# A change to a kernel

A Trainium2 kernel in raw Bass. Each change is traced through the code before it is run; then its result is given, and at the end why.

## The inputs

From the reference program:

~~~python
kernel_name = 'mk_flamingo_gated_d2_seqx_r8_e8e5f8'
~~~

The reference program's inputs, by name, type and shape:

~~~text
x: float32 [16, 64, 128]
ctx_1024: float32 [16, 64, 128]
mask_BxS2_ff1: float32 [16, 64]
g_xattn: float32 [2]
g_ffn: float32 [2]
L0_xattn_Wk: float32 [128, 128]
L0_xattn_bk: float32 [128]
L0_xattn_Wq: float32 [128, 128]
L0_xattn_bq: float32 [128]
L0_xattn_Wv: float32 [128, 128]
L0_xattn_bv: float32 [128]
L0_xattn_W1: float32 [128, 512]
L0_xattn_b1: float32 [512]
L0_xattn_W2: float32 [512, 128]
L0_xattn_b2: float32 [128]
L0_ffn_qweights: int32 [6, 128, 128]
L0_ffn_scales: float32 [6, 128, 8]
L0_ffn_biases: float32 [6, 128]
L0_ffn_lora_a: float32 [6, 32, 128]
L0_ffn_lora_b: float32 [6, 128, 32]
L0_ffn_ln_gamma: float32 [3, 128]
L0_ffn_ln_beta: float32 [3, 128]
L1_xattn_wq: float32 [128, 128]
L1_xattn_wk: float32 [128, 128]
L1_xattn_wv: float32 [128, 128]
L1_xattn_ln_gamma: float32 [128]
L1_xattn_ln_beta: float32 [128]
L1_xattn_dense_w: float32 [128, 128]
L1_xattn_dense_b: float32 [128]
L1_ffn_gate_w: float32 [8, 128]
L1_ffn_w1_stacked: float32 [8, 128, 704]
L1_ffn_w2_stacked: float32 [8, 352, 128]
~~~

## The kernel

This version passes the check below. Parts that the changes do not touch are left out, as marked.

~~~python
from contextlib import ExitStack
import concourse.bass as bass
from concourse import mybir
ALU = mybir.AluOpType
ACT = mybir.ActivationFunctionType
AX = mybir.AxisListType
F32 = mybir.dt.float32
BF16 = mybir.dt.bfloat16
I32 = mybir.dt.int32
U32 = mybir.dt.uint32
D = 128
S = 64
T = 8
HT = 4
HALF = 512
NH = 16
HD = 8
E = 8
INTER = 352
KC = [(0, 128), (128, 128), (256, 96)]
NEG = -1.0e30
R_BK, R_BQ, R_BV, R_B1, R_FB, R_FG, R_FBETA, R_LG, R_LB, R_GATE, R_MASK, R_END = 0, 1, 2, 3, 7, 13, 16, 19, 20, 21, 29, 37
KV_BANK = (5, 6, 7, 5)
def kv_batches(hf, g):
    return [8 * hf + 2 * m + g % 2 for m in (range(3), [3])[g // 2]]
def down_chain(hf):
    ffn = [(n, hf, i) for i in range(3) for n in ("y", "yT", "z")]
# ... lines 28 to 57 stand in the diff
    with ExitStack() as ctx:
        def sb(name, shape, dt=F32):
            return ctx.enter_context(nc.sbuf_tensor(name, shape, dt))
        def sem(name):
            return ctx.enter_context(nc.semaphore(name))
        ps = ctx.enter_context(nc.psum_tensor("ps", [128, 8, 512], F32))
        X = sb("X", [128, T, D])
        CX = sb("CX", [128, T, D])
        PR = sb("PR", [R_END, 128])
        PC = sb("PC", [128, R_END])
        wkqv = sb("wkqv", [128, 3, D])
        w1_sb = sb("w1_sb", [128, 4, D])
        w2_sb = sb("w2_sb", [128, 4, D])
        rows = sb("rows", [1, 8, D])
        bcast = sb("bcast", [128, 2, D])
# ... lines 73 to 78 left out
        wqkv1 = sb("wqkv1", [128, 3, D])
        dw_sb = sb("dw_sb", [128, D])
        ew1 = sb("ew1", [128, 2, 2 * INTER])
        ew2 = sb("ew2", [128, 2, 3, D])
        ident = sb("ident", [128, 128])
        identb = sb("identb", [128, 128], BF16)
        causal = sb("causal", [128, 8, S], BF16)
        hm = sb("hm", [128, NH])
        hmT = sb("hmT", [NH, 128])
        blk = sb("blk", [128, NH, HD])
        par = sb("par", [128, NH, HD])
        pairsel = sb("pairsel", [128, 4])
        neghalf = sb("neghalf", [128, HT])
        ones = sb("ones", [1, 128])
        iota8 = sb("iota8", [128, 8])
        XN = sb("XN", [128, T, D])
        XT = sb("XT", [128, 2, HALF])
# ... lines 96 to 102 stand in the diff
        mx = sb("mx", [128, 2, NH])
        sm = sb("sm", [128, 2, NH])
        rc = sb("rc", [128, 2, NH])
        rT = sb("rT", [NH, 2, 128])
        o0 = sb("o0", [128, 2, 2, S])
        o1 = sb("o1", [128, 2, 2, S])
        o2 = sb("o2", [128, 2, 2, S])
        AT = sb("AT", [128, 2, HALF])
        hE = P[0:64].rearrange("p a h s -> p (a h s)").rearrange("p (f n e) -> p f n e", f=2, e=HD)
# ... lines 112 to 117 left out
        YN = sb("YN", [128, T, D])
        gT = AT
        kp = sb("kp", [128, T, D])
        vx = sb("vx", [128, T, 132])
        kvx = sb("kvx", [128, 16, 144])
        zz = sb("zz", [128, 4, 2, NH])
        AO = CX
        kn, vn = AO, YN
        bst = sb("bst", [128, HT, 6])
        NLN = len(LN_SMALL)
# ... lines 128 to 132 left out
        topi = sb("topi", [128, T, 8], U32)
        topf = sb("topf", [128, T, 8])
        dl = sb("dl", [128, T])
        el = sb("el", [128, T])
        den = sb("den", [128, T])
        tw = sb("tw", [128, T, 2])
# ... lines 139 to 152 stand in the diff
            "params", "ctxT", "v", "x1T", "k", "q", "lbT", "weT", "k1", "v1", "kv", "scores", "probsT", "heads",
            "recT", "up", "down", "x2T", "y", "yT", "z", "x3T", "q1", "q1T", "att", "hE", "attT", "dense",
# ... lines 155 to 172 stand in the diff
                     (R_FB, 6, fbias), (R_FG, 3, ln_g), (R_FBETA, 3, ln_b), (R_LG, 1, row(lg1)),
                     (R_LB, 1, row(lb1)), (R_GATE, 8, gate_w), (R_MASK, 8, mask.rearrange("(t b) s -> t (b s)", b=2))]
# ... lines 175 to 201 stand in the diff
            sp.dma_start(gts[:, 2:4], g_ffn.partition_broadcast(128)).then_inc(ld["gates"], 16)
            def load_expert(e, slot):
                sp.dma_start(ew1[:, slot, :], w1s[e]).then_inc(ld_e[slot], 16)
                w2e = w2s[e]
                sp.dma_start(ew2[:, slot, 0:2, :], w2e[0:256, :].rearrange("(c p) d -> p c d", p=128)).then_inc(ld_e[slot], 16)
                sp.dma_start(ew2[0:96, slot, 2, :], w2e[256:352, :]).then_inc(ld_e[slot], 16)
            load_expert(0, 0)
            load_expert(1, 1)
            with sp.Fori(1, E // 2) as i:
                for slot in range(2):
                    sp.wait_ge(F["oe"], 2 * i + slot - 1)
                    load_expert(2 * i + slot, slot)
            with sp.Fori(0, E // 2) as i:
                for slot in range(2):
                    sp.wait_ge(F["oe"], 2 * i + slot + E - 1)
                    load_expert(2 * i + slot, slot)
            ov = out.rearrange("(t b) s d -> (b s) t d", b=2)
            for hf in range(2):
                sp.wait_ge(M["oe_read"], E * (hf + 1))
                sp.dma_start(ov[:, HT * hf:HT * hf + HT, :], X[:, HT * hf:HT * hf + HT, :]).then_inc(stored, 16)
            sp.wait_ge(stored, 32)
        @block.gpsimd
        def _(pool):
            g = nc.gpsimd
            n = [0]
            def link(ins):
# ... lines 228 to 270 stand in the diff
                for t in range(HT):
                    last = pe.transpose(ps[:, bank, 128 * t:128 * t + 128], src[:, t, :], ident[:])
                last.then_inc(out_sem, 1)
            def tiles(t, hf):
                return t[:, HT * hf:HT * hf + HT, :]
            def tokens_out(bank, srcT, weights, bias_row=None, extra=()):
                for t in range(HT):
# ... lines 278 to 281 left out
                    for k, (l, r) in enumerate(pairs):
                        last = pe.matmul(o, l, r, start=(k == 0), stop=(k == len(pairs) - 1))
                return last
            def params():
                pe.wait_ge(pool_step, 2)
                pe.wait_ge(ld["pr"], 16 * 11)
# ... lines 288 to 295 stand in the diff
                pe.wait_ge(M["x1T_sb"], hf + 1)
                if hf == 1:
                    pe.wait_ge(M["vm_sb"], 3)
                pe.matmul(ps[:, (1, 6)[hf], :], wkqv[:, 0, :], XT[:, hf, :], start=True, stop=True).then_inc(F["k"], 1)
                pe.matmul(ps[:, (2, 7)[hf], :], wkqv[:, 1, :], XT[:, hf, :], start=True, stop=True).then_inc(F["q"], 1)
            def ctxT(hf):
                pe.wait_ge(ld["ctx"], 16)
# ... lines 303 to 308 stand in the diff
                    src = CT[:, c // 2, (4 * (c % 2) + b) * S:(4 * (c % 2) + b) * S + S]
                    for dup in range(2):
                        last = pe.matmul(ps[64 * dup:64 * dup + 64, (5, 6, 7, 3)[c], 128 * b:128 * b + 128], src,
                                         wkqv[:, 2, :], start=True, stop=True)
                last.then_inc(F["v"], 1)
            def weights():
                pe.wait_ge(ld["q"], 64)
                pe.wait_ge(M["k_sb"], 2)
                for n in range(6):
                    last = pe.transpose(ps[0:32, 5 + n // 4, 128 * (n % 4):128 * (n % 4) + 128], lb_sb[:, n, :], ident[:])
                last.then_inc(F["lbT"], 1)
                pe.wait_ge(M["lbT_sb"], 1)
                pe.wait_ge(M["wdq_sb"], 1)
                for n in range(6):
                    o = ps[:, 5 + n // 4, 128 * (n % 4):128 * (n % 4) + 128]
                    pe.matmul(o, wdq[:, n, :], ident[:], start=True, stop=False)
                    last = pe.matmul(o, la_sb[:, n, :], lbT[:, n, :], start=False, stop=True)
                last.then_inc(F["weT"], 1)
            def k1(hf):
# ... lines 328 to 345 stand in the diff
                        pe.wait_ge(M["kvx_sb"], n - 2 if g else n)
                    for k, b in enumerate(kv_batches(hf, g)):
                        h0 = 64 * (b % 2)
                        last = pe.matmul(ps[:, KV_BANK[g], 132 * k:132 * k + 130], kp[h0:h0 + 64, b // 2, :],
                                         vx[h0:h0 + 64, b // 2, 0:130], start=True, stop=True)
                    last.then_inc(F["kv"], 1)
            def S_(t):
# ... lines 353 to 361 stand in the diff
                    pe.matmul(ps[:, hb, :], identb[:], causal[:].rearrange("p a s -> p (a s)"), start=True, stop=False)
# ... lines 363 to 371 stand in the diff
                    if n >= 2:
                        pe.wait_ge(M["probsT_sb"], n - 1)
                    else:
                        pe.wait_ge(M["vm_sb"], 4)
                    for k in range(4):
                        pr = 4 * gq + k
# ... lines 378 to 383 stand in the diff
                pe.transpose(ps[0:NH, 4, 0:128], rc[:, t % 2, :], ident[:]).then_inc(F["recT"], 1)
                pe.wait_ge(M["recT_sb"], t + 1)
                pe.matmul(ps[:, 4, 128:256], hmT[:], rT[:, t % 2, :], start=True, stop=True)
                pe.wait_ge(M["probsT_sb"], 2 * t + 2)
                for b in range(2):
                    for r in range(4):
                        last = pe.matmul(ps[32 * r:32 * r + 32, 4, 256 + 128 * b:384 + 128 * b],
                                         Vm[:, 2 * t + b, 32 * r:32 * r + 32],
                                         PT[:, t % 2, 2 * r:2 * r + 2, 64 * b:64 * b + 64], start=True, stop=True)
                last.then_inc(F["heads"], 1)
            def up(hf):
                pe.wait_ge(ld["mlp"], 32)
                pe.wait_ge(M["AT_sb"], 4 * hf + 4)
                if hf == 0:
                    pe.wait_ge(M["kvx_sb"], 8)
                for j in range(4):
                    if j == 3:
                        pe.wait_ge(M["up_sb"], 4 * hf + 1)
# ... lines 402 to 408 stand in the diff
                        pe.matmul(o, H1[:, j, 128 * t:128 * t + 128], w2_sb[:, j, :], start=(j == 0), stop=False)
                    last = pe.matmul(o, ones[:], rows[:, 0, :], start=False, stop=True)
                last.then_inc(F["down"], 1)
            def x2T(hf):
                pe.wait_ge(M["x2"], hf + 1)
                transposes(dbank(hf, 2), tiles(XN, hf), F["x2T"])
            def y(hf, i):
                pe.wait_ge(M["z_sb" if i else "x2T_sb"], nth("z", hf, i - 1) + 1 if i else hf + 1)
                tokens_out(dbank(hf, 0), hT[:, hf, :], weT[:, 2 * i, :], rows[:, 1 + i, :]).then_inc(F["y"], 1)
            def yT(hf, i):
                pe.wait_ge(M["yn"], nth("yT", hf, i) + 1)
                transposes(dbank(hf, 1), tiles(YN, hf), F["yT"])
# ... lines 421 to 429 left out
                transposes(dbank(hf, 0), tiles(XN, hf), F["x3T"])
# ... lines 431 to 435 left out
                transposes(dbank(hf, 2), tiles(YN, hf), F["q1T"])
# ... lines 437 to 460 left out
                transposes(dbank(hf, 0), tiles(XN, hf), F["x4T"])
            def gate(hf):
                pe.wait_ge(M["x4T_sb"], hf + 1)
                for t in range(HT):
                    last = pe.matmul(ps[:, dbank(hf, 1), 8 * t:8 * t + 8], XT[:, hf, 128 * t:128 * t + 128],
                                     PC[:, R_GATE:R_GATE + 8], start=True, stop=True)
                last.then_inc(F["gate"], 1)
            def chunk(c, slot, j, hf):
                k0, kn = KC[j]
# ... lines 470 to 474 left out
            def products(r, slot):
                pe.wait_ge(M["act_sb"], 3 * r + 4)
                pe.wait_ge(M["oe_read"], r)
                for t in range(HT):
                    for j, (k0, kn) in enumerate(KC):
# ... lines 480 to 486 stand in the diff
                    chunk_first()
# ... lines 488 to 493 stand in the diff
                pe.wait_ge(M["act_sb"], 3 * r + 4)
                if r > 0:
                    pe.wait_ge(M["oe_read"], r)
                for t in range(HT):
                    for j, (k0, kn) in enumerate(KC):
                        last = pe.matmul(ps[:, 7, 128 * t:128 * t + 128], am[0:kn, slot, j, 128 * t:128 * t + 128],
                                         ew2[0:kn, slot, j, :], start=(j == 0), stop=(j == 2))
                last.then_inc(F["oe"], 1)
# ... lines 502 to 505 left out
            def rounds():
                pe.wait_ge(ld_e[0], 48 * (E // 2 + 1))
                pe.wait_ge(M["x4T_sb"], 2)
                chunk(3 * E, 0, 0, 1)
                with pe.Fori(0, E // 2 - 1) as i:
                    for slot in range(2):
                        r = 2 * i + (E + slot)
                        chunk(3 * r + 1, slot, 1, 1)
                        chunk(3 * r + 2, slot, 2, 1)
                        pe.wait_ge(ld_e[1 - slot], 48 * i + 48 * (E // 2 + 1 + slot))
# ... lines 516 to 525 stand in the diff
        @block.scalar
        def _(act):
            a = nc.scalar
            def evacuate(dst, src, want, count, done):
                act.wait_ge(F[want], count)
                a.copy(dst, src).then_inc(M[done], 1)
            def ctxT(hf):
                evacuate(CT[:, hf, :], ps[:, 3 + hf, :], "ctxT", hf + 1, "ctxT_sb")
            def x1(hf):
                evacuate(XT[:, hf, :], ps[:, (0, 5)[hf], :], "x1T", hf + 1, "x1T_sb")
            def kq(hf):
                act.wait_ge(M["params_sb"], 1)
                act.wait_ge(F["k"], hf + 1)
                a.activation(kT[:, hf, :], ps[:, (1, 6)[hf], :], ACT.Identity, bias=PC[:, R_BK:R_BK + 1]).then_inc(M["k_sb"], 1)
                act.wait_ge(F["q"], hf + 1)
                a.activation(qT[:, hf, :], ps[:, (2, 7)[hf], :], ACT.Identity, bias=PC[:, R_BQ:R_BQ + 1]).then_inc(M["q_sb"], 1)
            def weights():
                for dst, src, want, done in ((lbT, ps[0:32], "lbT", "lbT_sb"), (weT, ps, "weT", "weT_sb")):
                    act.wait_ge(F[want], 1)
                    a.copy(dst[:, 0:4, :].rearrange("p n d -> p (n d)"), src[:, 5, :])
                    a.copy(dst[:, 4:6, :].rearrange("p n d -> p (n d)"), src[:, 6, 0:256]).then_inc(M[done], 1)
# ... lines 547 to 559 stand in the diff
            def up(hf):
                if hf == 1:
                    act.wait_ge(F["down"], 1)
                for j in range(4):
                    act.wait_ge(F["up"], 4 * hf + j + 1)
                    a.activation(H1[:, j, :], ps[:, dbank(hf, j % 3), :], ACT.Gelu,
                                 bias=PC[:, R_B1 + j:R_B1 + j + 1]).then_inc(M["up_sb"], 1)
            def down(hf):
                if hf == 0:
                    act.wait_ge(ld["gates"], 32)
                    a.activation(tg[:], gts[:], ACT.Tanh).then_inc(M["tanh_sb"], 1)
            def x2T(hf):
                evacuate(hT[:, hf, :], ps[:, dbank(hf, 2), :], "x2T", hf + 1, "x2T_sb")
            def yT(hf, i):
# ... lines 574 to 587 left out
            def attT(hf):
                act.wait_ge(F["attT"], hf + 1)
                for b in range(2):
                    last = a.copy(AT[:, hf, :].rearrange("c (t b h q) -> c b q t h", t=HT, b=2, h=NH)[:, b],
                                  ps[:, dbank(hf, 1), 256 * b:256 * b + 256].rearrange("c (q t h) -> c q t h", q=4, t=HT))
                last.then_inc(M["attT_sb"], 1)
            def x4T(hf):
                evacuate(XT[:, hf, :], ps[:, dbank(hf, 0), :], "x4T", hf + 1, "x4T_sb")
            def route(hf):
                act.wait_ge(M["dlog"], hf + 1)
                a.activation(el[:, HT * hf:HT * hf + HT], dl[:, HT * hf:HT * hf + HT], ACT.Exp).then_inc(M["el_sb"], 1)
            def silu(c, par_, j):
                kn = KC[j][1]
# ... lines 601 to 616 stand in the diff
        @block.vector
        def _(dve):
            v = nc.vector
            n = [0]
            ln = [0]
            def link(ins):
                n[0] += 1
                ins.then_inc(dve_step, 1)
                dve.wait_ge(dve_step, n[0])
            def stats(src):
                for t in range(HT):
                    ins = v.bn_stats(bst[:, t, :], src[:, t, :])
                link(ins)
                for t in range(HT):
                    ins = v.bn_aggr(mv[:, ln[0], t, :], bst[:, t, :])
                ins.then_inc(M["ln_var"], 1)
                ln[0] += 1
                dve.wait_ge(M["ln_var"], ln[0])
                return ln[0] - 1
            def normalize(i, src, dst):
                dve.wait_ge(M["ln_rstd"], i + 1)
                for t in range(HT):
                    ins = v.tensor_scalar(dst[:, t, :], src[:, t, :], mv[:, i, t, 0:1], rstd[:, i, t:t + 1],
                                          ALU.subtract, ALU.mult)
                return ins
            def tiles(t, hf):
                return t[:, HT * hf:HT * hf + HT, :]
            def flat(t, hf):
                return tiles(t, hf).rearrange("p t d -> p (t d)")
            def bank(b):
                return ps[:, b, :].rearrange("p (t d) -> p t d", t=HT)
            ids = {}
            def params():
# ... lines 650 to 663 stand in the diff
                dve.wait_ge(F["v"], c + 1)
                v.tensor_tensor(Vm[:, 4 * c:4 * c + 4, :], ps[:, (5, 6, 7, 3)[c], :].rearrange("p (b d) -> p b d", b=4),
                                par[:].rearrange("p h d -> p (h d)").unsqueeze(1).to_broadcast([128, 4, 128]),
                                ALU.mult).then_inc(M["vm_sb"], 1)
# ... lines 668 to 670 left out
            def weights():
                dve.wait_ge(ld["q"], 64)
                link(v.tensor_copy(wf, qw_sb[:]))
                link(v.tensor_scalar(wf, wf, 1.0 / 7.5, -1.0, ALU.mult, ALU.add))
                v.tensor_tensor(wdq[:].rearrange("p n (g k) -> p (n g) k", g=8),
# ... lines 676 to 700 stand in the diff
                    bs = kv_batches(hf, g)
                    nb = len(bs)
                    kvb = ps[:, KV_BANK[g], 0:132 * nb].rearrange("p (b d) -> p b d", b=nb)
                    v.tensor_tensor(kvx[:, bs[0]:bs[-1] + 1:2, 0:D], kvb[:, :, 0:D],
                                    blk[:].rearrange("p h d -> p (h d)").unsqueeze(1).to_broadcast([128, nb, D]), ALU.mult)
                    for b in range(nb):
                        ins = v.tensor_scalar(kvx[:, bs[b], D:D + NH], hm[:], kvb[:, b, D:D + 1], None, ALU.mult)
                    ins.then_inc(M["kvx_sb"], 1)
            def S_(t):
                sc = ps[:, 0:2, :].rearrange("p u (h s) -> p (u h) s", s=S)
                dve.wait_ge(F["scores"], t + 1)
                link(v.tensor_reduce(mx[:, t % 2, :], sc, axis=AX.X, op=ALU.max))
                if t > 1:
                    dve.wait_ge(F["probsT"], 2 * t - 2)
# ... lines 715 to 727 stand in the diff
                if t > 1:
                    dve.wait_ge(M["AT_sb"], t - 1)
                    dve.wait_ge(M["heads_sb"], t - 1)
                ob = ps[:, 4, 256:512].rearrange("p (b j q) -> p b j q", b=2, j=2)
                link(v.tensor_scalar(o0[:, s], ob[:, :, 0, :], pairsel[:, 0:1], None, ALU.mult))
                link(v.scalar_tensor_tensor(o1[:, s], ob[:, :, 1, :], pairsel[:, 1:2], o0[:, s], ALU.mult, ALU.add))
                v.tensor_tensor(o2[:, s].rearrange("p b s -> p (b s)"), o1[:, s].rearrange("p b s -> p (b s)"),
                                ps[:, 4, 128:256], ALU.mult).then_inc(M["heads_sb"], 1)
            def add_gated(g, b, hf):
                link(v.scalar_tensor_tensor(flat(X, hf), ps[:, b, :], tg[:, g:g + 1], flat(X, hf), ALU.mult, ALU.add))
            def down(hf):
                dve.wait_ge(M["tanh_sb"], 1)
                dve.wait_ge(F["down"], hf + 1)
# ... lines 741 to 818 left out
            def gated(c, slot, j, par_):
                kn = KC[j][1]
                dve.wait_ge(M["silu"], c + 1)
                v.tensor_tensor(am[0:kn, slot, j, :], ps[0:kn, PAIR[par_][1], :], sg[0:kn, par_, :], ALU.mult).then_inc(M["act_sb"], 1)
            def add_round(r, slot, hf, first=False):
                dve.wait_ge(F["oe"], r + 1)
                if not first:
                    dve.wait_ge(M["oe_read"], r)
                for t in range(HT):
# ... lines 828 to 834 stand in the diff
                if r >= 2:
# ... lines 836 to 843 stand in the diff
                    add_round(r, slot, hf)
            def rounds():
                with dve.Fori(0, E // 2) as i:
                    for slot in range(2):
                        r = 2 * i + (E + slot)
                        dve.wait_ge(F["oe"], r - 1)
                        dve.wait_ge(M["oe_read"], r)
                        v.tensor_copy(wcur[:, slot, :].unsqueeze(2), wexp[:, HT:T, bass.ds(2 * i + slot, 1)])
# ... lines 852 to 860 stand in the diff
_INS = ['x', 'ctx_1024', 'mask_BxS2_ff1', 'g_xattn', 'g_ffn', 'L0_xattn_Wk', 'L0_xattn_bk', 'L0_xattn_Wq', 'L0_xattn_bq',
        'L0_xattn_Wv', 'L0_xattn_bv', 'L0_xattn_W1', 'L0_xattn_b1', 'L0_xattn_W2', 'L0_xattn_b2', 'L0_ffn_qweights',
# ... lines 863 to 865 left out
def kernel(**inputs):
# ... lines 867 to 871 left out
    arrays, args = {}, []
    for name in _INS:
        a = _np.ascontiguousarray(inputs[name])
        arrays[f"in_{name}_dram"] = a
        args.append(nc.dram_tensor(f"in_{name}_dram", a.shape, _mybir.dt.from_np(a.dtype), kind="ExternalInput").ap())
# ... lines 877 to 880 left out
~~~

## The check

Each version is built for the chip and then run in the instruction-level simulator with its race detector on. The run must end, and the outputs must be finite and agree with the reference within bounds. A version can fail by a data race, a semaphore race, a deadlock, NaN or inf, wrong values, a read of memory that it has not written, or a refusal by the build. The simulator fills memory that was never written with NaN and refuses most reads of bytes that still belong to an earlier tile. The race detector takes semaphore waits and drains, with what follows from them, as order. Queue order serves between TensorE's matmuls and transposes, except in the row-tile case below; on another engine it does not order a compute instruction's write after an earlier compute instruction's read, whatever the distance. It also counts as data races, when nothing orders them, two engines on one PSUM bank and 32-partition quadrant, reads included; two matmuls from different row tiles of one tiling mode into one bank and quadrant; and two Pool instructions in which different Q7 cores both read or both write the same 16 partitions, the cores being counted from each operand's start partition. A wait on an engine's compute instruction covers its earlier compute instructions. Most reads of SBUF or PSUM bytes last written under another tensor's name are refused, padding included.

## Change 1, to the kernel above

~~~diff
--- before.py
+++ after.py
@@ -28,30 +28,30 @@
     return [(n, hf) for n in ("up", "down", "x2T")] + ffn + [
         (n, hf) for n in ("x3T", "q1", "q1T", "att", "hE", "attT", "dense", "X3", "x4T", "gate", "route")]
 def order():
-    out = [("params",), ("x1", 0), ("kq", 0), ("ctxT", 0), ("ctxT", 1)] + [("v", c) for c in range(4)]
-    out += [("x1", 1), ("S", 0), ("kq", 1), ("S", 1), ("T", 0), ("weights",), ("k1", 0), ("S", 2), ("T", 1),
-            ("v1", 0), ("k1", 1), ("S", 3), ("T", 2), ("v1", 1), ("kv", 0), ("S", 4), ("T", 3), ("kv", 1)]
+    out = [("x1", 0), ("params",), ("kq", 0), ("K", 0), ("x1", 1), ("ctxT", 0), ("S", 0), ("ctxT", 1)]
+    out += [("v", c) for c in range(4)]
+    out += [("K", 1), ("S", 1), ("kq", 1), ("T1", 0), ("k1", 0), ("K", 2), ("T2", 0), ("S", 2), ("k1n", 0), ("T1", 1), ("weights",),
+            ("T2", 1), ("K", 3), ("S", 3), ("v1", 0), ("T1", 2), ("k1", 1), ("v1n", 0), ("T2", 2), ("K", 4), ("S", 4), ("k1n", 1),
+            ("T1", 3), ("v1", 1), ("T2", 3), ("v1n", 1), ("kv", 0), ("K", 5), ("S", 5), ("T1", 4), ("kv", 1), ("T2", 4)]
     first, second = down_chain(0), down_chain(1)
-    for t in range(5, 9):
-        n = 1 if t < 6 else 2
-        out += ([("S", t)] if t < T else []) + first[:n] + [("T", t - 1)] + first[n:2 * n]
-        first = first[2 * n:]
-    while first:
-        out += [first.pop(0)] + ([second.pop(0)] if second else [])
-    r = 0
+    for t in range(5, 8):
+        if t < 7:
+            out += [("K", t + 1), first.pop(0), ("S", t + 1)]
+        for s in ("T1", "T2"):
+            out += [first.pop(0), first.pop(0), (s, t)]
+    while len(second) > 7:
+        out += ([first.pop(0)] if first else []) + [second.pop(0)]
+    rounds = [(s, r) for r in range(E) for s in ("Ra", "Rb")]
+    out += first
     while second:
-        out += [second.pop(0)]
-        if r < E and (len(second) % 2 or len(second) < 3):
-            out += [("R", r)]
-            r += 1
-    out += [("R", k) for k in range(r, E)] + [("rounds",)]
-    return out
+        out += [second.pop(0), rounds.pop(0)]
+    return out + rounds + [("rounds",)]
 ORDER = order()
 def nth(name, hf, i):
     return [s for s in ORDER if s[0] == name].index((name, hf, i))
 PAIR = ((0, 1), (5, 6))
-LN_SMALL = [s[0] in ("k1", "v1", "q1", "dense") for s in ORDER
-            if s[0] in ("x1", "k1", "v1", "down", "y", "q1", "dense", "X3") or (s[0] == "z" and s[2] == 2)]
+LN_STEPS = [s for s in ORDER if s[0] in ("x1", "k1", "v1", "down", "y", "q1", "dense", "X3") or (s[0] == "z" and s[2] == 2)]
+LN_SMALL = [s[0] in ("k1", "v1", "q1", "dense") for s in LN_STEPS]
 def flamingo(nc, x, ctx_in, mask, g_xattn, g_ffn, Wk, bk, Wq, bq, Wv, bv, W1, b1, W2, b2,
              qw, scales, fbias, lora_a, lora_b, ln_g, ln_b, wq1, wk1, wv1, lg1, lb1,
              dense_w, dense_b, gate_w, w1s, w2s, out):
@@ -96,7 +96,7 @@
         CT = sb("CT", [128, 2, HALF])
         kT = sb("kT", [128, 2, HALF])
         qT = sb("qT", [128, 2, HALF])
-        Km = sb("Km", [128, NH, 2 * HALF])
+        Km = sb("Km", [128, 2, NH, 128])
         Vm = sb("Vm", [128, 16, D])
         P = sb("P", [128, 2, NH, S])
         PT = sb("PT", [128, 2, 8, 128])
@@ -139,14 +139,15 @@
         oh = sb("oh", [128, T, 2, 8])
         wexp = sb("wexp", [128, T, 8])
         wcur = sb("wcur", [128, 2, HT])
-        sg = Km[:, 0:2, 0:HALF]
-        am = Km[:, 2:8, 0:HALF].rearrange("p (a j) n -> p a j n", a=2)
-        names = ["x", "ctx", "pr", "wkqv", "mlp", "rows", "gates", "q", "l1"]
+        sg = sb("sg", [128, 2, HALF])
+        am = sb("am", [128, 2, 3, HALF])
+        names = ["bcast", "ctx", "pr", "wkqv", "mlp", "rows", "gates", "q", "l1"]
         ld = {n: sem("ld_" + n) for n in names}
-        kmask = [sem("keys_placed_0"), sem("keys_placed_1")]
+        ld_x = [sem("ld_x_0"), sem("ld_x_1")]
         ld_e = [sem("ld_expert_even"), sem("ld_expert_odd")]
         stored = sem("stored")
         consts = sem("consts_ready")
+        hm_ready = sem("head_mask_ready")
         pool_step = sem("pool_step")
         dve_step = sem("dve_step")
         F = {n: sem("pe_" + n) for n in [
@@ -155,18 +156,29 @@
             "x4T", "gate", "h", "oe"]}
         M = {n: sem(n) for n in [
             "params_sb", "ctxT_sb", "vm_sb", "x1", "x1T_sb", "k_sb", "q_sb", "wdq_sb", "lbT_sb", "weT_sb",
-            "k1_read", "v1_read", "kp_sb", "vx_sb", "kvx_sb", "centered", "exped", "sums", "probsT_sb", "recT_sb",
+            "kp_sb", "vx_sb", "kvx_sb", "centered", "exped", "sums", "probsT_sb", "recT_sb",
             "heads_sb", "AT_sb", "up_sb", "x2", "x2T_sb", "yn", "gT_sb", "z_sb", "x3",
             "x3T_sb", "q1_read", "q1T_sb", "relu_sb", "att_sb", "hE_sb", "attT_sb", "dense_read", "x4", "x4T_sb",
             "gate_read", "dlog", "el_sb", "silu", "act_sb", "oe_read", "tanh_sb",
-            "ln_var", "ln_rstd", "km_zero"]}
+            "ln_var", "ln_rstd", "keys_lo", "keys_hi", "kn", "vn"]}
         block = ctx.enter_context(nc.Block())
         def dbank(hf, k):
             return ((5, 6, 7), (2, 3, 4))[hf][k]
+        def place_keys(eng, calls, t, part):
+            hf, hs = t // HT, slice(8 * part, 8 * part + 8)
+            eng.wait_ge(M["k_sb"], hf + 1)
+            if t > 1:
+                eng.wait_ge(F["scores"], t - 1)
+            calls.tensor_tensor(Km[:, t % 2, hs, :],
+                                kT[:, hf, 128 * (t % HT):128 * (t % HT) + 128].unsqueeze(1).to_broadcast([128, 8, 128]),
+                                hm[:, hs].unsqueeze(2).to_broadcast([128, 8, 128]),
+                                ALU.mult).then_inc(M[("keys_lo", "keys_hi")[part]], 1)
         @block.sync
         def _(sp):
-            sp.dma_start(X[:], x.rearrange("(t b) s d -> (b s) t d", b=2)).then_inc(ld["x"], 16)
+            xv = x.rearrange("(t b) s d -> (b s) t d", b=2)
             row = lambda a: a.rearrange("(a d) -> a d", d=128)
+            for hf in range(2):
+                sp.dma_start(X[:, HT * hf:HT * hf + HT, :], xv[:, HT * hf:HT * hf + HT, :]).then_inc(ld_x[hf], 16)
             for i, w in enumerate((Wk, Wq, Wv)):
                 sp.dma_start(wkqv[:, i, :], w).then_inc(ld["wkqv"], 16)
             stack = [(R_BK, 1, row(bk)), (R_BQ, 1, row(bq)), (R_BV, 1, row(bv)), (R_B1, 4, row(b1)),
@@ -175,27 +187,19 @@
             for r, n, src in stack:
                 sp.dma_start(PR[r:r + n, :], src).then_inc(ld["pr"], 16)
             sp.dma_start(CX[:], ctx_in.rearrange("(t b) s d -> (b s) t d", b=2)).then_inc(ld["ctx"], 16)
-            def place_keys(hf):
-                sp.wait_ge(M["km_zero"], 1)
-                sp.wait_ge(M["k_sb"], hf + 1)
-                for h in range(NH):
-                    sp.dma_start(Km[HD * h:HD * h + HD, h, HALF * hf:HALF * hf + HALF],
-                                 kT[HD * h:HD * h + HD, hf, :]).then_inc(kmask[hf], 16)
-            place_keys(0)
+            for i, w in enumerate((wq1, wk1, wv1)):
+                sp.dma_start(wqkv1[:, i, :], w).then_inc(ld["l1"], 16)
+            sp.dma_start(dw_sb[:], dense_w).then_inc(ld["l1"], 16)
+            sp.dma_start(bcast[:, 0, :], lg1.partition_broadcast(128)).then_inc(ld["bcast"], 16)
+            sp.dma_start(bcast[:, 1, :], lb1.partition_broadcast(128)).then_inc(ld["bcast"], 16)
             sp.dma_start(qw_sb[:], qw.rearrange("n o d -> o n d")).then_inc(ld["q"], 16)
             sp.dma_start(sc_sb[:], scales.rearrange("n o g -> o n g")).then_inc(ld["q"], 16)
             sp.dma_start(la_sb[:], lora_a.rearrange("n r d -> r n d")).then_inc(ld["q"], 16)
             sp.dma_start(lb_sb[:], lora_b.rearrange("n o r -> o n r")).then_inc(ld["q"], 16)
-            for i, w in enumerate((wq1, wk1, wv1)):
-                sp.dma_start(wqkv1[:, i, :], w).then_inc(ld["l1"], 16)
-            sp.dma_start(dw_sb[:], dense_w).then_inc(ld["l1"], 16)
             sp.dma_start(rows[:, 0, :], row(b2)).then_inc(ld["rows"], 16)
             for j, n in enumerate((0, 2, 4, 5)):
                 sp.dma_start(rows[:, 1 + j, :], fbias[n:n + 1, :]).then_inc(ld["rows"], 16)
             sp.dma_start(rows[:, 5, :], row(dense_b)).then_inc(ld["rows"], 16)
-            sp.dma_start(bcast[:, 0, :], lg1.partition_broadcast(128)).then_inc(ld["rows"], 16)
-            sp.dma_start(bcast[:, 1, :], lb1.partition_broadcast(128)).then_inc(ld["rows"], 16)
-            place_keys(1)
             sp.dma_start(w1_sb[:].rearrange("p c d -> p (c d)"), W1).then_inc(ld["mlp"], 16)
             sp.dma_start(w2_sb[:], W2.rearrange("(c p) d -> p c d", p=128)).then_inc(ld["mlp"], 16)
             sp.dma_start(gts[:, 0:2], g_xattn.partition_broadcast(128)).then_inc(ld["gates"], 16)
@@ -228,43 +232,74 @@
                 n[0] += 1
                 ins.then_inc(pool_step, 1)
                 pool.wait_ge(pool_step, n[0])
-            def rstd_of(i):
+            def rstd_of(*step):
+                i = LN_STEPS.index(step)
                 pool.wait_ge(M["ln_var"], i + 1)
                 link(g.tensor_scalar(ve[:, i, :], mv[:, i, :, 1], 1e-6 if LN_SMALL[i] else 1e-5, 1.0, ALU.add, ALU.mult))
                 g.tensor_tensor(rstd[:, i, :], ve[:, i, :], neghalf[:], ALU.pow).then_inc(M["ln_rstd"], 1)
-            g.memset(neghalf[:], -0.5)
-            g.memset(causal[:], 0.0)
-            g.memset(ones[:], 1.0)
+            g.memset(ident[:], 0.0)
             g.memset(hm[:], 1.0)
-            g.memset(hmT[:], 1.0)
-            g.memset(par[:], 1.0)
-            g.memset(ident[:], 0.0)
-            link(g.memset(identb[:], 0.0))
+            link(g.memset(neghalf[:], -0.5))
             link(g.affine_select(out=ident[:], in_=ident[:], compare_op=ALU.not_equal, fill=1.0, base=0,
                                  pattern=[[-1, 128]], channel_multiplier=1))
-            rstd_of(0)
-            g.affine_select(out=identb[:], in_=identb[:], compare_op=ALU.not_equal, fill=1.0, base=0,
-                            pattern=[[-1, 128]], channel_multiplier=1)
-            pv = par[:].rearrange("p (g two) d -> p g two d", two=2)
-            link(g.memset(pv[0:64, :, 1, :], 0.0))
             link(g.affine_select(out=hm[:], in_=hm[:], compare_op=ALU.is_ge, fill=0.0, base=0,
                                  pattern=[[-HD, NH]], channel_multiplier=1))
-            link(g.memset(pv[64:128, :, 0, :], 0.0))
             link(g.affine_select(out=hm[:], in_=hm[:], compare_op=ALU.is_ge, fill=0.0, base=HD - 1,
                                  pattern=[[HD, NH]], channel_multiplier=-1))
-            link(g.affine_select(out=hmT[:], in_=hmT[:], compare_op=ALU.is_ge, fill=0.0, base=0,
-                                 pattern=[[1, 128]], channel_multiplier=-HD))
-            link(g.affine_select(out=hmT[:], in_=hmT[:], compare_op=ALU.is_ge, fill=0.0, base=HD - 1,
-                                 pattern=[[-1, 128]], channel_multiplier=HD))
-            for b in range(2):
-                c = causal[64 * b:64 * b + 64, :, :]
-                link(g.affine_select(out=c, in_=c, compare_op=ALU.is_gt, fill=NEG, base=0,
-                                     pattern=[[0, 8], [-1, S]], channel_multiplier=1))
-                link(g.memset(causal[64 * b:64 * b + 1, :, 0:1], 0.0))
-            g.iota(iota8[:], [[1, 8]], base=0, channel_multiplier=0, allow_small_or_imprecise_dtypes=True)
-            g.memset(vx[:], 1.0).then_inc(consts, 1)
-            for i in range(1, NLN):
-                rstd_of(i)
+            g.engine_nop().then_inc(hm_ready, 1)
+            def x1(hf):
+                rstd_of("x1", hf)
+                if hf == 0:
+                    g.memset(causal[:], 0.0)
+                    g.memset(ones[:], 1.0)
+                    g.memset(hmT[:], 1.0)
+                    g.memset(par[:], 1.0)
+                    g.memset(vx[:], 1.0)
+                    link(g.memset(identb[:], 0.0))
+                    g.affine_select(out=identb[:], in_=identb[:], compare_op=ALU.not_equal, fill=1.0, base=0,
+                                    pattern=[[-1, 128]], channel_multiplier=1)
+                    pv = par[:].rearrange("p (g two) d -> p g two d", two=2)
+                    link(g.memset(pv[0:64, :, 1, :], 0.0))
+                    link(g.memset(pv[64:128, :, 0, :], 0.0))
+                    link(g.affine_select(out=hmT[:], in_=hmT[:], compare_op=ALU.is_ge, fill=0.0, base=0,
+                                         pattern=[[1, 128]], channel_multiplier=-HD))
+                    link(g.affine_select(out=hmT[:], in_=hmT[:], compare_op=ALU.is_ge, fill=0.0, base=HD - 1,
+                                         pattern=[[-1, 128]], channel_multiplier=HD))
+                    for b in range(2):
+                        c = causal[64 * b:64 * b + 64, :, :]
+                        link(g.affine_select(out=c, in_=c, compare_op=ALU.is_gt, fill=NEG, base=0,
+                                             pattern=[[0, 8], [-1, S]], channel_multiplier=1))
+                        link(g.memset(causal[64 * b:64 * b + 1, :, 0:1], 0.0))
+                    g.iota(iota8[:], [[1, 8]], base=0, channel_multiplier=0,
+                           allow_small_or_imprecise_dtypes=True).then_inc(consts, 1)
+            def K(t):
+                place_keys(pool, g, t, 1)
+            def ctx_side(src, name, hf):
+                def b_(c):
+                    return bcast[:, c, :].unsqueeze(1).to_broadcast([128, HT, D])
+                tl = src[:, HT * hf:HT * hf + HT, :]
+                if name == "kn":
+                    pool.wait_ge(ld["bcast"], 32)
+                pool.wait_ge(M[name], hf + 1)
+                link(g.tensor_tensor(tl, tl, b_(0), ALU.mult))
+                link(g.tensor_tensor(tl, tl, b_(1), ALU.add))
+                if name == "kn":
+                    link(g.tensor_scalar(tl, tl, 0.0, 1e-6, ALU.max, ALU.add))
+                for t in range(HT * hf, HT * hf + HT):
+                    ins = g.tensor_scalar(kp[:, t, :] if name == "kn" else vx[:, t, 0:D], src[:, t, :],
+                                          PC[:, R_MASK + t:R_MASK + t + 1], None, ALU.mult)
+                ins.then_inc(M["kp_sb" if name == "kn" else "vx_sb"], 1)
+            for name, *args in ORDER:
+                if name == "x1":
+                    x1(*args)
+                elif name == "K":
+                    K(*args)
+                elif name == "k1n":
+                    ctx_side(kn, "kn", *args)
+                elif name == "v1n":
+                    ctx_side(vn, "vn", *args)
+                elif (name, *args) in LN_STEPS:
+                    rstd_of(name, *args)
         @block.tensor
         def _(pe):
             def transposes(bank, src, out_sem):
@@ -288,8 +323,6 @@
                 pe.transpose(ps[:, 7, 0:R_END], PR[:, :], ident[0:R_END, 0:R_END]).then_inc(F["params"], 1)
             def x1(hf):
                 pe.wait_ge(M["x1"], hf + 1)
-                if hf == 1:
-                    pe.wait_ge(M["vm_sb"], 1)
                 transposes((0, 5)[hf], tiles(XN, hf), F["x1T"])
             def kq(hf):
                 pe.wait_ge(ld["wkqv"], 48)
@@ -303,6 +336,8 @@
                 transposes(3 + hf, tiles(CX, hf), F["ctxT"])
             def values(c):
                 pe.wait_ge(M["ctxT_sb"], c // 2 + 1)
+                if c == 0:
+                    pe.wait_ge(M["x1T_sb"], 2)
                 if c == 2:
                     pe.wait_ge(M["params_sb"], 1)
                 for b in range(4):
@@ -328,18 +363,18 @@
                 pe.wait_ge(ld["l1"], 64)
                 pe.wait_ge(M["q_sb"], 2)
                 if hf == 1:
-                    pe.wait_ge(M["k1_read"], 1)
+                    pe.wait_ge(M["kn"], 1)
                 tokens_out(7, CT[:, hf, :], wqkv1[:, 1, :]).then_inc(F["k1"], 1)
             def v1(hf):
                 pe.wait_ge(M["weT_sb"], 1)
                 if hf == 1:
-                    pe.wait_ge(M["v1_read"], 1)
+                    pe.wait_ge(M["vn"], 1)
                 tokens_out(5, CT[:, hf, :], wqkv1[:, 2, :]).then_inc(F["v1"], 1)
             def kv(hf):
                 pe.wait_ge(M["kp_sb"], hf + 1)
                 pe.wait_ge(M["vx_sb"], hf + 1)
-                pe.wait_ge(M["v1_read"], 2)
-                pe.wait_ge(M["k1_read"], 2)
+                pe.wait_ge(M["vn"], 2)
+                pe.wait_ge(M["kn"], 2)
                 for g in range(4):
                     n = 4 * hf + g
                     if n >= 3:
@@ -353,9 +388,9 @@
                 hf = t // HT
                 if t == 0:
                     pe.wait_ge(consts, 1)
-                if t % HT == 0:
-                    pe.wait_ge(kmask[hf], 16 * NH)
-                    pe.wait_ge(M["q_sb"], hf + 1)
+                pe.wait_ge(M["q_sb"], hf + 1)
+                pe.wait_ge(M["keys_lo"], t + 1)
+                pe.wait_ge(M["keys_hi"], t + 1)
                 if t > 0:
                     pe.wait_ge(M["centered"], t)
                 for hb in range(2):
@@ -363,9 +398,9 @@
                     for b in range(2):
                         tok = t * 128 + 64 * b
                         last = pe.matmul(ps[64 * b:64 * b + 64, hb, :], qT[:, hf, tok % HALF:tok % HALF + S],
-                                         Km[:, 8 * hb:8 * hb + 8, tok:tok + S], start=False, stop=True)
+                                         Km[:, t % 2, 8 * hb:8 * hb + 8, S * b:S * b + S], start=False, stop=True)
                 last.then_inc(F["scores"], 1)
-            def T_(t):
+            def T1(t):
                 pe.wait_ge(M["exped"], t + 1)
                 for gq in range(2):
                     n = 2 * t + gq
@@ -378,6 +413,7 @@
                         last = pe.transpose(ps[:, 2 + gq, 128 * k:128 * k + 128],
                                             P[:, t % 2, 2 * pr:2 * pr + 2, :].rearrange("p a s -> p (a s)"), ident[:])
                     last.then_inc(F["probsT"], 1)
+            def T2(t):
                 pe.wait_ge(M["sums"], t + 1)
                 if t > 0:
                     pe.wait_ge(M["heads_sb"], t)
@@ -402,7 +438,7 @@
                     pe.matmul(ps[:, dbank(hf, j % 3), :], w1_sb[:, j, :], AT[:, hf, :], start=True, stop=True).then_inc(F["up"], 1)
             def down(hf):
                 pe.wait_ge(M["up_sb"], 4 * hf + 4)
-                pe.wait_ge(ld["rows"], 16 * 8)
+                pe.wait_ge(ld["rows"], 16 * 6)
                 for t in range(HT):
                     o = ps[:, dbank(hf, 1), 128 * t:128 * t + 128]
                     for j in range(4):
@@ -480,7 +516,7 @@
                         last = pe.matmul(ps[:, 7, 128 * t:128 * t + 128], am[0:kn, slot, j, 128 * t:128 * t + 128],
                                          ew2[0:kn, slot, j, :], start=(j == 0), stop=(j == 2))
                 last.then_inc(F["oe"], 1)
-            def R(r):
+            def Ra(r):
                 if r == 0:
                     pe.wait_ge(M["gate_read"], 1)
                     pe.wait_ge(ld_e[0], 48)
@@ -488,6 +524,8 @@
                 hf, slot = r // E, r % 2
                 chunk(3 * r + 1, slot, 1, hf)
                 chunk(3 * r + 2, slot, 2, hf)
+            def Rb(r):
+                hf, slot = r // E, r % 2
                 if r % E < E - 1:
                     pe.wait_ge(ld_e[1 - slot], 48 * ((r + 1) // 2 + 1))
                     chunk(3 * r + 3, 1 - slot, 0, hf)
@@ -516,10 +554,11 @@
                         chunk(3 * r + 3, 1 - slot, 0, 1)
                         products(r, slot)
                 for r in (2 * E - 2, 2 * E - 1):
-                    R(r)
-            STEPS = dict(params=params, x1=x1, kq=kq, ctxT=ctxT, v=values, S=S_, T=T_, weights=weights, k1=k1, v1=v1, kv=kv,
+                    Ra(r)
+                    Rb(r)
+            STEPS = dict(params=params, x1=x1, kq=kq, ctxT=ctxT, v=values, S=S_, T1=T1, T2=T2, weights=weights, k1=k1, v1=v1, kv=kv,
                          up=up, down=down, x2T=x2T, y=y, yT=yT, z=z, x3T=x3T, q1=q1, q1T=q1T, att=att, hE=hE_,
-                         attT=attT, dense=dense, x4T=x4T, gate=gate, R=R, rounds=rounds)
+                         attT=attT, dense=dense, x4T=x4T, gate=gate, Ra=Ra, Rb=Rb, rounds=rounds)
             for name, *args in ORDER:
                 if name in STEPS:
                     STEPS[name](*args)
@@ -547,13 +586,14 @@
             def S_(t):
                 act.wait_ge(M["centered"], t + 1)
                 a.activation(P[:, t % 2], P[:, t % 2], ACT.Exp).then_inc(M["exped"], 1)
-            def T_(t):
+            def T1(t):
                 for gq in range(2):
                     n = 2 * t + gq
                     if t > 1:
                         act.wait_ge(F["heads"], t - 1)
                     evacuate(PT[:, t % 2, 4 * gq:4 * gq + 4, :].rearrange("p n q -> p (n q)"), ps[:, 2 + gq, :],
                              "probsT", n + 1, "probsT_sb")
+            def T2(t):
                 act.wait_ge(M["heads_sb"], t + 1)
                 a.activation(AT[:, t // HT, 128 * (t % HT):128 * (t % HT) + 128], o2[:, t % 2].rearrange("p b s -> p (b s)"),
                              ACT.Identity, bias=PC[:, R_BV:R_BV + 1]).then_inc(M["AT_sb"], 1)
@@ -601,16 +641,18 @@
                 act.wait_ge(F["h"], c + 1)
                 act.wait_ge(M["act_sb"], c)
                 a.activation(sg[0:kn, par_, :], ps[0:kn, PAIR[par_][0], :], ACT.Silu).then_inc(M["silu"], 1)
-            def R(r):
-                for j in range(3):
+            def Ra(r):
+                for j in range(2):
                     silu(3 * r + j, (3 * r + j) % 2, j)
+            def Rb(r):
+                silu(3 * r + 2, r % 2, 2)
             def rounds():
                 with act.Fori(0, E // 2) as i:
                     for slot in range(2):
                         for j in range(3):
                             silu(6 * i + (3 * E + 3 * slot + j), (3 * slot + j) % 2, j)
-            STEPS = dict(ctxT=ctxT, x1=x1, kq=kq, weights=weights, S=S_, T=T_, up=up, down=down, x2T=x2T, yT=yT, x3T=x3T,
-                         q1T=q1T, hE=hE_, attT=attT, x4T=x4T, route=route, R=R, rounds=rounds)
+            STEPS = dict(ctxT=ctxT, x1=x1, kq=kq, weights=weights, S=S_, T1=T1, T2=T2, up=up, down=down, x2T=x2T, yT=yT, x3T=x3T,
+                         q1T=q1T, hE=hE_, attT=attT, x4T=x4T, route=route, Ra=Ra, Rb=Rb, rounds=rounds)
             for name, *args in ORDER:
                 if name in STEPS:
                     STEPS[name](*args)
@@ -650,14 +692,13 @@
                 dve.wait_ge(F["params"], 1)
                 v.tensor_copy(PC[:], ps[:, 7, 0:R_END]).then_inc(M["params_sb"], 1)
             def x1(hf):
-                if hf == 0:
-                    dve.wait_ge(ld["x"], 16)
+                dve.wait_ge(ld_x[hf], 16)
                 i = stats(tiles(X, hf))
                 normalize(i, tiles(X, hf), tiles(XN, hf)).then_inc(M["x1"], 1)
-                if hf == 0:
-                    for h in range(NH):
-                        last = v.memset(Km[:, h, :], 0.0)
-                    last.then_inc(M["km_zero"], 1)
+            def K(t):
+                if t == 0:
+                    dve.wait_ge(hm_ready, 1)
+                place_keys(dve, v, t, 0)
             def values(c):
                 if c == 0:
                     dve.wait_ge(consts, 1)
@@ -676,25 +717,16 @@
                                 wf.rearrange("p n (g k) -> p (n g) k", g=8),
                                 sc_sb[:].rearrange("p n g -> p (n g)").unsqueeze(2).to_broadcast([128, 48, 16]),
                                 ALU.mult).then_inc(M["wdq_sb"], 1)
-            def ctx_side(src, bk_, name, hf):
-                dve.wait_ge(ld["rows"], 16 * 8)
-                dve.wait_ge(F[name], hf + 1)
-                i = stats(bank(bk_))
-                normalize(i, bank(bk_), tiles(src, hf)).then_inc(M[name + "_read"], 1)
-                dve.wait_ge(M[name + "_read"], hf + 1)
-                for c, op in ((0, ALU.mult), (1, ALU.add)):
-                    link(v.tensor_tensor(tiles(src, hf), tiles(src, hf), bcast[:, c, :].unsqueeze(1).to_broadcast([128, HT, D]), op))
-                if src is kn:
-                    link(v.tensor_scalar(tiles(src, hf), tiles(src, hf), 0.0, 1e-6, ALU.max, ALU.add))
-                for t in range(HT):
-                    g = HT * hf + t
-                    ins = v.tensor_scalar(kp[:, g, :] if src is kn else vx[:, g, 0:D], src[:, g, :],
-                                          PC[:, R_MASK + g:R_MASK + g + 1], None, ALU.mult)
-                ins.then_inc(M["kp_sb" if src is kn else "vx_sb"], 1)
             def k1(hf):
-                ctx_side(kn, 7, "k1", hf)
+                dve.wait_ge(F["k1"], hf + 1)
+                ids["k", hf] = stats(bank(7))
+            def k1n(hf):
+                normalize(ids["k", hf], bank(7), tiles(kn, hf)).then_inc(M["kn"], 1)
             def v1(hf):
-                ctx_side(vn, 5, "v1", hf)
+                dve.wait_ge(F["v1"], hf + 1)
+                ids["v", hf] = stats(bank(5))
+            def v1n(hf):
+                normalize(ids["v", hf], bank(5), tiles(vn, hf)).then_inc(M["vn"], 1)
             def kv(hf):
                 for g in range(4):
                     dve.wait_ge(F["kv"], 4 * hf + g + 1)
@@ -715,13 +747,15 @@
                     dve.wait_ge(M["sums"], t - 1)
                 v.tensor_tensor(P[:, t % 2], sc, mx[:, t % 2, :].unsqueeze(2).to_broadcast([128, NH, S]),
                                 ALU.subtract).then_inc(M["centered"], 1)
-            def T_(t):
+            def T1(t):
                 s = t % 2
                 dve.wait_ge(M["exped"], t + 1)
                 link(v.tensor_reduce(sm[:, s, :], P[:, s], axis=AX.X, op=ALU.add))
                 if t > 1:
                     dve.wait_ge(F["recT"], t - 1)
                 v.reciprocal(rc[:, s, :], sm[:, s, :]).then_inc(M["sums"], 1)
+            def T2(t):
+                s = t % 2
                 dve.wait_ge(F["recT"], t + 1)
                 v.tensor_copy(rT[:, s, :], ps[0:NH, 4, 0:128]).then_inc(M["recT_sb"], 1)
                 dve.wait_ge(F["heads"], t + 1)
@@ -828,7 +862,7 @@
                     ins = v.scalar_tensor_tensor(X[:, HT * hf + t, :], ps[:, 7, 128 * t:128 * t + 128],
                                                  wcur[:, slot, t:t + 1], X[:, HT * hf + t, :], ALU.mult, ALU.add)
                 ins.then_inc(M["oe_read"], 1)
-            def R(r):
+            def Ra(r):
                 hf, slot = r // E, r % 2
                 if r == 0:
                     v.engine_nop().then_inc(M["act_sb"], 1)
@@ -836,8 +870,11 @@
                     dve.wait_ge(F["oe"], r - 1)
                     dve.wait_ge(M["oe_read"], r - 1)
                 v.tensor_copy(wcur[:, slot, :], wexp[:, HT * hf:HT * hf + HT, r % E])
-                for j in range(3):
+                for j in range(2):
                     gated(3 * r + j, slot, j, (3 * r + j) % 2)
+            def Rb(r):
+                hf, slot = r // E, r % 2
+                gated(3 * r + 2, slot, 2, r % 2)
                 if r % E > 0:
                     add_round(r - 1, 1 - slot, hf, r == 1)
                 if r % E == E - 1 and hf == 0:
@@ -852,9 +889,9 @@
                         for j in range(3):
                             gated(3 * r + j, slot, j, (3 * slot + j) % 2)
                         add_round(r, slot, 1)
-            STEPS = dict(params=params, x1=x1, v=values, weights=weights, k1=k1, v1=v1, kv=kv, S=S_, T=T_, down=down, x2T=x2T,
+            STEPS = dict(params=params, x1=x1, v=values, weights=weights, k1=k1, v1=v1, k1n=k1n, v1n=v1n, kv=kv, S=S_, K=K, T1=T1, T2=T2, down=down, x2T=x2T,
                          y=y, yT=yT, z=z, x3T=x3T, q1=q1, q1T=q1T, att=att, dense=dense, X3=X3, x4T=x4T, gate=gate,
-                         route=route, R=R, rounds=rounds)
+                         route=route, Ra=Ra, Rb=Rb, rounds=rounds)
             for name, *args in ORDER:
                 if name in STEPS:
                     STEPS[name](*args)
~~~

### Trace

1. Hunks in order.
 - `order()`: `params` follows `x1 0`; new steps K, T1/T2, k1n/v1n, Ra/Rb; rounds start in the last seven steps of half 1.
 - `LN_STEPS` names the layer-norm indices.
 - `Km` becomes `[128, 2, NH, 128]`; `sg` and `am` become own tensors.
 - Semaphores: `ld_x`, `bcast`, `hm_ready`, `keys_lo/hi`, `kn`, `vn` come; `kmask`, `km_zero`, `k1_read`, `v1_read`, `ld["x"]` go.
 - `place_keys` moves from DMA to DVE (heads 0-7) and Pool (heads 8-15).
 - SP: X in two DMAs, `bcast` on its own semaphore, `rows` down to six.
 - Pool: constants reordered, affine/mask work of `ctx_side` moved in, loop over ORDER.
 - PE, ACT, DVE: waits and splits to match.

2. Space and fresh memory. Km falls from 16*1024*4 = 64 KiB to 16 KiB per partition; sg adds 4 KiB and am 12 KiB, so the total falls. `am[0:kn]` and `sg[0:kn]` are written over the partitions that are read. Every Km byte of a slot is written by the two `tensor_tensor` calls, so the old zeroing is not needed.

3. Pool start. Step 1 of `pool_step` is now the neghalf memset, step 2 the ident select; PE's `pe.wait_ge(pool_step, 2)` in params still means ident is ready. Does `x1 0`, now ahead of params, read ident unready? It waits `M["x1"]` 1, which DVE raises after `ln_rstd` 1, which Pool raises after its linked ident select. Ordered. hm's two selects are linked before `engine_nop` raises `hm_ready`; DVE's K(0) waits for it.

4. Later constants. The par, causal, hmT and identb memsets come before `link(g.memset(identb[:], 0.0))`; the half-partition calls `pv[64:128]` and `causal[64 * b...]` start on other cores' partitions, but each is linked, so a semaphore wait separates the Q7 cores, as the Trainium skill's GPSIMD page asks. The iota raises `consts` last and covers the rest.

5. Keys. K(0), K(1) wait `k_sb` 1. K(2) waits `F["scores"]` 1: slot 0 was read by scores 0. K(7) waits scores 6: slot 1 was read by scores 5. S(t) waits both key counts at t+1. K(4) needs `k_sb` 2, raised by `kq 1` after S1. Shapes: `[128, 8, 128]` from kT broadcast and hm broadcast, all SBUF fp32, legal on both engines. Rhs `S * b:S * b + S` matches the 128-token slice `t % HT`; values agree with the old placement.

6. Early banks. S0 writes 0 and 1; `q_sb` 1 covers ACT's earlier reads of bank 0 (x1T) and bank 1 (k). `x1 1` takes bank 5, unused until then, so the dropped `vm_sb` wait is not missed. v0 writes bank 5 after `x1T_sb` 2; v2 bank 7 after `params_sb`; v3 bank 3 after `ctxT_sb` 2. kq 1 writes 6 and 7 after `vm_sb` 3. T1(0) writes 2 and 3 after `vm_sb` 4, with q's bank 2 read covered by `q_sb` 1. T2(0) uses bank 4, whose ctxT read v2 already waited for.

7. Middle banks. k1 0 writes bank 7 after `q_sb` 2. Weights write 5 and 6 after `k_sb` 2. v1 0 writes 5 after `weT_sb`. k1 1 waits `kn` 1, raised by the DVE normalize that last reads bank 7; v1 1 waits `vn` 1 likewise. kv waits both at 2. Stats and normalize are now separated, yet no engine touches bank 7 or 5 between them.

8. Layer-norm indices. DVE's stats run x1 0, x1 1, k1 0, v1 0, k1 1, v1 1, and so on; Pool's `LN_STEPS.index` follows the same ORDER. `ids["v", 0]` keeps the index while the stats of k1 1 run.

9. Pool's `ctx_side`. kn is CX: the last PE read of CX, ctxT, precedes k1 on PE, and DVE waited `F["k1"]`. PC is written by DVE before `kn`, so that wait covers it. `bcast` waits 32, two DMAs. In-place steps are linked. Could DVE overwrite YN (vn) while Pool reads it? PE kv waits `vx_sb`, DVE kv waits `F["kv"]`, and y comes later. vx columns 128-129 come from Pool's own memset, covered by `vx_sb`. `rows` now counts 1+4+1 = 6, and down waits 96.

10. Deadlock by order. Pool's sequence: x1 0, K0, x1 1, K1, k1 0, K2, k1n 0, K3, v1 0, k1 1, v1n 0, K4, k1n 1, v1 1, v1n 1, K5. Each wait looks to an earlier ORDER step or an earlier part of the same step: k1n 0 needs DVE after S2, whose keys came from K2 before it; v1n 0 needs rstd index 3, produced at Pool's v1 0. K6 waits scores 5, K7 scores 6. ACT's S0 needs `centered` before ctxT 1, and DVE's S0 needs only banks 0 and 1. No cycle appears.

11. T1/T2. T2(t) always precedes T1(t+1), so PT, rc and bank 4 keep their old waits. S6 follows T1(4), and S7 follows T1(5), so P's slots are free. x3T 0 and q1 0 fall between T1(7) and T2(7); the half-0 banks from `dbank` are 5-7, apart from 2-4. The q1 body is left out.

12. Rounds. The first chain is left with 9 steps after T2(7); second runs 16 steps, then hE 1, Ra0, attT 1, Rb0 ... route 1, Ra3. gate and route of half 0 are earlier. Rb's silu parity (3r+2)%2 equals r%2. products(r) waits `act_sb` 3r+4: one nop plus 3r+3 gated calls, the last of them in Rb(r). DVE's add_round(r-1) needs `oe` r from PE's Rb(r-1). Half 1 uses banks 2-4 while rounds use 0, 1, 5, 6, 7. The final `Ra(r); Rb(r)` for r = 14, 15 repeat the old R.

13. Unseen: `wf` is used without slicing, so it may alias a tensor whose definition is left out; weights now follow k1n 0. The printed lines do not decide it, nor `blk` and `pairsel`.

14. No printed line fails. The riskiest new access is Pool's write of Km's upper heads into a slot PE has read, closed by `eng.wait_ge(F["scores"], t - 1)`; next is vn in YN, closed through `vx_sb` and `F["kv"]`. The forecast is a pass, with the unseen aliases as the main doubt.

Verdict before the run: it passes the check (chance of passing: 82 in 100).

### Result

The version passed the check.

## Why change 1 passed

A near version deadlocked:

~~~text
DeadlockException: Deadlock detected!
simulate(): machine quiescent with 24 timeline(s) still parked — deadlock:
  core 0 I-1517: parked on SemWait { wait: SyncWait { sync_type: semaphore, id: 163, ant_name: Some("centered"), wait_mode: sem_ge_imm, wait_value: Some(6), wait_reg: None }, receive_overhead_ns: 8 }
  core 0 I-1938: parked on SemWait { wait: SyncWait { sync_type: semaphore, id: 128, ant_name: Some("pe_kv"), wait_mode: sem_ge_imm, wait_value: Some(1), wait_reg: None }, receive_overhead_ns: 7 }
[cut]
~~~

From that version to this one:

~~~diff
--- before.py
+++ after.py
@@ -33,5 +33,5 @@
     out += [("K", 1), ("S", 1), ("kq", 1), ("T1", 0), ("k1", 0), ("K", 2), ("T2", 0), ("S", 2), ("k1n", 0), ("T1", 1), ("weights",),
             ("T2", 1), ("K", 3), ("S", 3), ("v1", 0), ("T1", 2), ("k1", 1), ("v1n", 0), ("T2", 2), ("K", 4), ("S", 4), ("k1n", 1),
-            ("T1", 3), ("v1", 1), ("T2", 3), ("kv", 0), ("v1n", 1), ("K", 5), ("S", 5), ("T1", 4), ("kv", 1), ("T2", 4)]
+            ("T1", 3), ("v1", 1), ("T2", 3), ("v1n", 1), ("kv", 0), ("K", 5), ("S", 5), ("T1", 4), ("kv", 1), ("T2", 4)]
     first, second = down_chain(0), down_chain(1)
     for t in range(5, 8):
~~~

The easiest place to break is the order of `kv` against the split value steps. PE's `kv(0)` has, before its first product, `pe.wait_ge(M["vn"], 2)`, because its products reuse bank 5, which value half 1 still occupies. Only DVE's `v1n` steps raise `vn`, and the second raise is in `v1n` of half 1.

DVE's own `kv(0)` begins with `dve.wait_ge(F["kv"], 4 * hf + g + 1)`, which is 1. DVE runs ORDER in sequence, so `("v1n", 1)` must stand before `("kv", 0)`. The line `("T2", 3), ("v1n", 1), ("kv", 0)` does that.

The near version swaps those two entries. DVE then parks on `pe_kv` at 1, as I-1938 shows, while PE waits for a `vn` of 2 that DVE would raise only afterwards. I-1517, parked on `centered` at 6, is likely ACT's `S_(5)`: DVE never reaches its own S step 5. PE's wait on `vn` is not among the printed lines of the message, so it is read from the code.

The deciding rule is a cyclic wait between two engines that each run their stream in order; it comes from the code, and the message agrees. Before the split, DVE raised `v1_read` inside `v1` itself, so `kv(0)` after `v1` 1 was safe.

On a chip. No chip run of this version is shown, and a pass in the simulator leaves that open.

The trace in hindsight. The forecast was right. Step 10 decided it with "No cycle appears", and step 7 noted that "kv waits both at 2". Neither step set `("v1n", 1)` against `("kv", 0)` on DVE, the pair that the near version swaps. Step 10 lists the correct Pool sequence, but Pool has no `kv` step, so that list does not test this cycle. The general claim holds in the code; its decisive instance was left untested.

Step 11 left the q1 body unseen, and step 13 rested on left-out lines about `wf`, `blk` and `pairsel`; the pass settles both for this checker.

To carry over. When a step is split into two in a shared order list, check for each semaphore moved into the later half that the engine which raises it reaches that half before any of its steps which waits, directly or through another engine, on its count.
